# Group norm, Hankel channel product, batch norm, ReLU and residual add

A Trainium2 kernel in raw Bass, and a series of changes to it. Each change is traced through the code, then its result is given.

With 512 channels `CT` is 4, and the kernel handles image pairs, each cut into `U` = 14 column chunks. In the first pass the Vector engine counts statistics of x, Activation normalises and writes the fp16 high halves, Vector and Pool write the low halves, and the Tensor engine forms each chunk in PSUM as four "whole" blocks or, for chunks in `THREE`, six "both", "low" and "high" blocks. Activation copies "both" blocks to `both_sb`, Vector adds the halves into `y_tmp` or `y_sb` and gathers batch statistics, and chunks in `SPILLED` go to DRAM. The second pass forms the other chunks again, applies batch norm and ReLU, and adds x. Counting semaphores order the engines, and `link` makes the Vector engine wait on its own instructions.

## The inputs

The reference program's inputs, by name, type and shape:

~~~text
x: float32 [32, 512, 56, 56]
L0_conv_conv: float32 [1023, 1, 1]
L0_conv_gamma: float32 [512]
L0_conv_beta: float32 [512]
~~~

## The kernel

This version passes the check below.

~~~python
from contextlib import ExitStack
import numpy as np
import concourse.bass as bass
from concourse import mybir
F32 = mybir.dt.float32
F16 = mybir.dt.float16
ALU = mybir.AluOpType
ACT = mybir.ActivationFunctionType
AX_X = mybir.AxisListType.X
P = 128
GROUPS = 32
GN_EPS = 1e-5
BN_EPS = 1e-5
G_SCALE = 64.0
W_MAX = 1024.0
SPILLED = (3, 6, 10, 13)
THREE = (0, 2, 3, 4, 6, 7, 9, 10, 11, 13)
LO_DVE = 2
THREE2 = (1, 4, 8, 11)
STORE_LAG = 4
def conv_block_kernel(nc, x, conv, gamma, beta, group_avg, out):
    B, C, S = x.shape
    CT = C // P
    NCH = 7
    N = S // NCH
    PAIRS = B // 2
    U = 2 * NCH
    WCOLS = (2 * CT - 1) * P
    DCOLS = (CT - 1) * P
    NBANK = 7
    TAPS = conv.shape[0]
    NSP = len(SPILLED)
    FORMED = [l for l in range(U) if l not in SPILLED]
    NF = len(FORMED)
    assert NF % 2 == 0 and FORMED[:2] == [0, 1]
    NT, NT2 = len(THREE), len(THREE2)
    CH = CT // 2
    YS = 2
    YT = NSP // YS
    SPLITS = 3
    assert NSP % YS == 0 and NT % 2 == 0 and set(SPILLED) <= set(THREE)
    def blocks_of(chunks, three):
        blocks = []
        for l in chunks:
            if l in three:
                blocks += [(l, "both", 0), (l, "both", 1), (l, "low", 0), (l, "high", 0), (l, "low", 1),
                           (l, "high", 1)]
            else:
                blocks += [(l, "whole", ot) for ot in range(CT)]
        first = [[b[0] for b in blocks].index(l) for l in chunks] + [len(blocks)]
        return blocks, first
    BLOCKS, FIRST = blocks_of(range(U), THREE)
    NB = len(BLOCKS)
    BLOCKS2, FIRST2 = blocks_of(FORMED, THREE2)
    NB2 = len(BLOCKS2)
    assert NB2 % (NBANK + 1) == 0 and set(THREE2) <= set(FORMED)
    SUMS = [(0, "low", 0), (2, "high", 0), (1, "low", 1), (3, "high", 1)]
    RESULTS = []
    for l in range(U):
        if l in SPILLED:
            RESULTS.append((l, 0))
        else:
            r = FORMED.index(l) - 2
            RESULTS.append((FORMED[r], 0) if r >= 0 else (FORMED[r + NF], -1))
    PLACE = {l: q + (U if offset else 0) for q, (l, offset) in enumerate(RESULTS)}
    RELEASE = [PLACE[FORMED[r - 2]] + 1 - 2 - (U if r < 2 else 0) for r in range(NF)]
    pairs = "(j h) (t p) s -> j h p t s"
    x_v = x.rearrange(pairs, h=2, p=P)
    out_v = out.rearrange(pairs, h=2, p=P)
    y_scratch = nc.dram_tensor("y_scratch", (PAIRS, NSP, P, CT * N), F32, kind="Internal").ap()
    y_v = y_scratch.rearrange("j i p (t s) -> j i p t s", t=CT)
    hankel_src = bass.AP(conv.tensor, 0, [[1, P], [1, WCOLS]])
    conv_rows = bass.AP(conv.tensor, 0, [[0, P], [1, TAPS]])
    with ExitStack() as ctx:
        def sb(name, shape, dt=F32):
            return ctx.enter_context(nc.sbuf_tensor(name, shape, dt))
        def sem(name):
            return ctx.enter_context(nc.semaphore(name))
        xbuf = sb("xbuf", [P, 2, CT, S])
        split = sb("split", [P, SPLITS, 2, CT + CH, N], F16)
        y_sb = sb("y_sb", [P, YS, CT, N])
        work = sb("work", [P, 5 * CT * N])
        hankel = work[:, 0:WCOLS]
        diffs = work[:, WCOLS:WCOLS + 2 * DCOLS].rearrange("p (a u) -> p a u", a=2)
        taps = work[:, WCOLS + 2 * DCOLS:WCOLS + 2 * DCOLS + TAPS]
        chunks = work[:, :].rearrange("p (i t n) -> p i t n", i=5, t=CT)
        y_tmp = chunks[:, 0]
        both_sb = chunks[:, 1].rearrange("p (a t) n -> p a t n", a=2)
        x_sum = chunks[:, 2].rearrange("p (a t) n -> p a t n", a=2)
        g2 = chunks[:, 0:2]
        r2 = chunks[:, 2:4]
        x_sum2 = chunks[:, 4].rearrange("p (a t) n -> p a t n", a=2)
        w_hi = sb("w_hi", [P, WCOLS], F16)
        w_lo = sb("w_lo", [P, WCOLS], F16)
        d_hi = sb("d_hi", [P, 2, DCOLS], F16)
        d_lo = sb("d_lo", [P, 2, DCOLS], F16)
        gavg = sb("gavg", [P, P])
        gam = sb("gam", [P, CT])
        bet = sb("bet", [P, CT])
        w_scale = sb("w_scale", [P, 4])
        x_stats = sb("x_stats", [P, 2, CT, NCH, 6])
        x_mv = sb("x_mv", [P, CT, 2])
        g_mean = sb("g_mean", [P, CT])
        dev = sb("dev", [P, CT])
        dev2 = sb("dev2", [P, CT])
        g_e = sb("g_e", [P, CT])
        g_var = sb("g_var", [P, CT])
        g_std = sb("g_std", [P, CT])
        g_r = sb("g_r", [P, CT])
        g_t = sb("g_t", [P, CT])
        coef = sb("coef", [P, 2, 2, CT])
        coef_all = sb("coef_all", [P, B, 2, CT])
        y_stats = sb("y_stats", [P, CT, NCH, 6])
        y_mv = sb("y_mv", [P, CT, B, 2])
        y_mv1 = sb("y_mv1", [P, CT, 2])
        fence = sb("fence", [P, 1])
        m_stats = sb("m_stats", [P, CT, 6])
        m_mv = sb("m_mv", [P, CT, 2])
        v_sum = sb("v_sum", [P, CT])
        b_var = sb("b_var", [P, CT])
        b_std = sb("b_std", [P, CT])
        b_r = sb("b_r", [P, CT])
        b_t = sb("b_t", [P, CT])
        bn_a = sb("bn_a", [P, CT])
        bn_b = sb("bn_b", [P, CT])
        banks = [ctx.enter_context(nc.psum_tensor(f"y_ps{i}", [P, 512], F32)) for i in range(NBANK)]
        stat_ps = ctx.enter_context(nc.psum_tensor("stat_ps", [P, 512], F32))
        banks2 = banks + [stat_ps]
        conv_in = sem("conv_in")
        const_in = sem("const_in")
        x_in = [[sem(f"x_in_{h}_{k}") for k in range(NCH)] for h in range(2)]
        w_ready = sem("w_ready")
        mv_ready = sem("mv_ready")
        gm_ready = sem("gm_ready")
        ge_ready = sem("ge_ready")
        gv_ready = sem("gv_ready")
        var_ready = sem("var_ready")
        std_ready = sem("std_ready")
        coef_ready = sem("coef_ready")
        g_ready = sem("g_ready")
        hi_ready = sem("hi_ready")
        lo_ready = sem("lo_ready")
        lo1_ready = sem("lo1_ready")
        x_sum_ready = sem("x_sum_ready")
        sum_hi_ready = sem("sum_hi_ready")
        sum_lo_ready = sem("sum_lo_ready")
        y_done = sem("y_done")
        both_moved = sem("both_moved")
        y_summed = sem("y_summed")
        y_counted = sem("y_counted")
        y_out = [sem(f"y_out_{i}") for i in range(YS)]
        dve_link = sem("dve_link")
        bvar_ready = sem("bvar_ready")
        bstd_ready = sem("bstd_ready")
        bn_ready = sem("bn_ready")
        y_back = [sem(f"y_back_{i}") for i in range(YS)]
        coef2_ready = sem("coef2_ready")
        g2_ready = sem("g2_ready")
        hi2_ready = sem("hi2_ready")
        lo2_ready = sem("lo2_ready")
        y2_done = sem("y2_done")
        x_sum2_ready = sem("x_sum2_ready")
        sum_hi2_ready = sem("sum_hi2_ready")
        sum_lo2_ready = sem("sum_lo2_ready")
        relu_ready = sem("relu_ready")
        bn_summed = sem("bn_summed")
        spill_link = sem("spill_link")
        sum_ready = sem("sum_ready")
        out_done = [sem(f"out_done_{i}") for i in range(U)]
        block = ctx.enter_context(nc.Block())
        def cols(k):
            return slice(k * N, (k + 1) * N)
        @block.sync
        def _(sp):
            def at(view, i, base):
                return view[base] if type(i) is int else view[base:][i]
            def chunk(view, i, base, l):
                return at(view, i, base)[l // NCH][:, :, cols(l % NCH)]
            def load_x(i, base, l):
                h, k = l // NCH, l % NCH
                sp.dma_start(xbuf[:, h, :, cols(k)], chunk(x_v, i, base, l)).then_inc(x_in[h][k], 16)
            def store_y(i, base, l):
                spill = SPILLED.index(l)
                slot = spill % YS
                sp.wait_ge(y_summed, CT * (NT * (i + base) + THREE.index(l) + 1))
                sp.dma_start(at(y_v, i, base)[spill], y_sb[:, slot]).then_inc(y_out[slot], 16)
            for l in range(2):
                load_x(0, 0, l)
            sp.dma_start(taps, conv_rows).then_inc(conv_in, 16)
            sp.dma_start(hankel, hankel_src).then_inc(conv_in, 16)
            sp.dma_start(gavg[:, :], group_avg).then_inc(const_in, 16)
            with nc.allow_non_contiguous_dma(reason="two vectors of 512 values"):
                sp.dma_start(gam[:, :], gamma.rearrange("(t p) -> p t", p=P)).then_inc(const_in, 16)
                sp.dma_start(bet[:, :], beta.rearrange("(t p) -> p t", p=P)).then_inc(const_in, 16)
            for l in range(2, U):
                load_x(0, 0, l)
            def pair(i, base, first=False, last=False):
                for l in range(U):
                    lagged = (l - 2) % U
                    if lagged in SPILLED and not (first and l < 2):
                        store_y(i, base + (l - 2) // U, lagged)
                    sp.wait_ge(lo_ready, U * (i + base) + l + 1)
                    sp.wait_ge(lo1_ready, U * (i + base) + l + 1)
                    load_x(i, 0 if last else base + 1, l)
            pair(0, 0, first=True)
            with sp.Fori(0, PAIRS - 2) as i:
                pair(i, 1)
            pair(0, PAIRS - 1, last=True)
            for l in range(U - 2, U):
                if l in SPILLED:
                    store_y(0, PAIRS - 1, l)
            def load_y(i, base, spill):
                sp.dma_start(y_sb[:, spill % YS], at(y_v, i, base)[spill]).then_inc(y_back[spill % YS], 16)
            for slot in range(YS):
                sp.wait_ge(y_out[slot], 16 * YT * PAIRS)
                sp.wait_ge(y_counted, CT * (U * (PAIRS - 1) + SPILLED[NSP - YS + slot] + 1))
                load_y(0, 0, slot)
            def store_out(i, base, q):
                l, offset = RESULTS[q]
                sp.wait_ge(sum_ready, U * (i + base) - 2 + q + 1)
                sp.dma_start(chunk(out_v, i, base + offset, l),
                             xbuf[:, l // NCH, :, cols(l % NCH)]).then_inc(out_done[l], 16)
            def reload_x(i, base, l):
                sp.wait_ge(out_done[l], 16 * (i + base))
                load_x(i, base, l)
            def pair2(i, base, first=False, last=False):
                for q in range(U):
                    if first and q < 2:
                        continue
                    store_out(i, base, q)
                    if RESULTS[q][0] in SPILLED:
                        spill = SPILLED.index(RESULTS[q][0]) + YS
                        if spill < NSP:
                            load_y(i, base, spill)
                        elif not last:
                            load_y(i, base + 1, spill - NSP)
                    if q >= STORE_LAG and not (first and q < STORE_LAG + 2):
                        l, offset = RESULTS[q - STORE_LAG]
                        if not (last and offset == 0):
                            reload_x(i, base + offset + 1, l)
                    if q < STORE_LAG and not first:
                        l, offset = RESULTS[q - STORE_LAG + U]
                        reload_x(i, base + offset, l)
            pair2(0, 0, first=True)
            with sp.Fori(0, PAIRS - 2) as i:
                pair2(i, 1)
            pair2(0, PAIRS - 1, last=True)
            for q in range(2):
                store_out(0, PAIRS, q)
            for l in range(U):
                sp.wait_ge(out_done[l], 16 * PAIRS)
        @block.vector
        def _(dve):
            v = nc.vector
            links = [0, 0]
            def link(ins):
                links[1] += 1
                ins.then_inc(dve_link, 1)
                dve.wait_ge(dve_link, links[0] + links[1])
            def count_x(j, l):
                h, k = l // NCH, l % NCH
                dve.wait_ge(x_in[h][k], 16 * (j + 1))
                for ct in range(CT):
                    last = v.bn_stats(x_stats[:, h, ct, k, :], xbuf[:, h, ct, cols(k)])
                return last
            def pass_wait(source):
                v.tensor_copy(fence[:, :], source)
            def channel_moments(h):
                pass_wait(x_stats[:, h, 0, NCH - 1, 0:1])
                for ct in range(CT):
                    last = v.bn_aggr(x_mv[:, ct, :], x_stats[:, h, ct, :, :].rearrange("p k s -> p (k s)"))
                last.then_inc(mv_ready, 1)
            def second_moments(image):
                dve.wait_ge(gm_ready, image + 1)
                link(v.tensor_copy(g_mean[:, :], stat_ps[:, 0:CT]))
                link(v.tensor_tensor(dev[:, :], x_mv[:, :, 0], g_mean[:, :], ALU.subtract))
                link(v.tensor_tensor(dev2[:, :], dev[:, :], dev[:, :], ALU.mult))
                v.tensor_tensor(g_e[:, :], x_mv[:, :, 1], dev2[:, :], ALU.add).then_inc(ge_ready, 1)
            def variance(image):
                dve.wait_ge(gv_ready, image + 1)
                v.tensor_scalar(g_var[:, :], stat_ps[:, CT:2 * CT], GN_EPS, None, ALU.add).then_inc(var_ready, 1)
            def newton(r, t, var, std):
                link(v.reciprocal(r, std))
                link(v.tensor_tensor(t, r, r, ALU.mult))
                link(v.tensor_tensor(t, t, var, ALU.mult))
                link(v.tensor_scalar(t, t, -0.5, 1.5, ALU.mult, ALU.add))
            def coefficients(image, h):
                dve.wait_ge(std_ready, image + 1)
                newton(g_r[:, :], g_t[:, :], g_var[:, :], g_std[:, :])
                link(v.scalar_tensor_tensor(coef[:, h, 0, :], g_r[:, :], G_SCALE, g_t[:, :], ALU.mult, ALU.mult))
                link(v.scalar_tensor_tensor(coef[:, h, 1, :], g_mean[:, :], -1.0, coef[:, h, 0, :],
                                            ALU.mult, ALU.mult))
                v.tensor_copy(coef_all[:, image], coef[:, h]).then_inc(coef_ready, 1)
            def make_lo(h, k, place, n):
                dve.wait_ge(hi_ready, n + 1)
                v.tensor_tensor(split[:, place, 1, 0:LO_DVE], xbuf[:, h, 0:LO_DVE, cols(k)],
                                split[:, place, 0, 0:LO_DVE],
                                ALU.subtract).then_inc(lo_ready, 1)
            def sum_y(j, l, first):
                t = THREE.index(l)
                y = y_sb[:, SPILLED.index(l) % YS] if l in SPILLED else y_tmp
                if l in SPILLED and not (first and SPILLED.index(l) < YS):
                    spill = SPILLED.index(l)
                    dve.wait_ge(y_out[spill % YS], 16 * (YT * j + spill // YS))
                if l not in SPILLED and not (first and l == 0):
                    dve.wait_ge(y_counted, CT * (U * j + l))
                for ot, kind, row in SUMS:
                    dve.wait_ge(both_moved, CH * (NT * j + t) + row + 1)
                    block = BLOCKS.index((l, kind, row))
                    dve.wait_ge(y_done, NB * j + block + 1)
                    v.tensor_tensor(y[:, ot, :], banks[block % NBANK][:, 0:N], both_sb[:, t % 2, row, :],
                                    ALU.add).then_inc(y_summed, 1)
            def count_y(j, l):
                if l in THREE:
                    y = y_sb[:, SPILLED.index(l) % YS] if l in SPILLED else y_tmp
                    for place, (ot, _, _) in enumerate(SUMS):
                        dve.wait_ge(y_summed, CT * (NT * j + THREE.index(l)) + place + 1)
                        v.bn_stats(y_stats[:, ot, l % NCH, :], y[:, ot, :]).then_inc(y_counted, 1)
                else:
                    for ot in range(CT):
                        block = FIRST[l] + ot
                        dve.wait_ge(y_done, NB * j + block + 1)
                        v.bn_stats(y_stats[:, ot, l % NCH, :],
                                   banks[block % NBANK][:, 0:N]).then_inc(y_counted, 1)
            def image_moments(image, n):
                dve.wait_ge(y_counted, CT * (n + 1))
                pass_wait(y_stats[:, 0, NCH - 1, 0:1])
                for ot in range(CT):
                    last = v.bn_aggr(y_mv1[:, ot, :], y_stats[:, ot, :, :].rearrange("p k s -> p (k s)"))
                link(last)
                return v.tensor_copy(y_mv[:, :, image, :], y_mv1[:, :, :])
            def set_up_kernel():
                dve.wait_ge(conv_in, 32)
                link(v.tensor_reduce(w_scale[:, 0:1], taps, AX_X, ALU.max, apply_absolute_value=True))
                link(v.tensor_scalar(w_scale[:, 0:1], w_scale[:, 0:1], 1e-15, 1.0 / W_MAX, ALU.max, ALU.mult))
                link(v.reciprocal(w_scale[:, 1:2], w_scale[:, 0:1]))
                link(v.tensor_scalar(hankel, hankel, w_scale[:, 1:2], None, ALU.mult))
                v.tensor_tensor(diffs[:, 0], hankel[:, 0:DCOLS], hankel[:, CH * P:CH * P + DCOLS], ALU.subtract)
                v.tensor_tensor(diffs[:, 1], hankel[:, CT * P:CT * P + DCOLS], hankel[:, CH * P:CH * P + DCOLS],
                                ALU.subtract)
                link(v.tensor_copy(w_hi[:, :], hankel))
                link(v.tensor_copy(d_hi[:, :, :], diffs))
                v.tensor_tensor(w_lo[:, :], hankel, w_hi[:, :], ALU.subtract)
                v.tensor_tensor(d_lo[:, :, :], diffs, d_hi[:, :, :], ALU.subtract).then_inc(w_ready, 1)
                link(v.tensor_scalar(w_scale[:, 3:4], w_scale[:, 1:2], G_SCALE, None, ALU.mult))
                link(v.tensor_tensor(w_scale[:, 2:3], w_scale[:, 3:4], w_scale[:, 3:4], ALU.mult))
                link(v.tensor_scalar(w_scale[:, 2:3], w_scale[:, 2:3], BN_EPS, None, ALU.mult))
            for l in range(2):
                count_x(0, l)
            set_up_kernel()
            for l in range(2, NCH):
                last = count_x(0, l)
            link(last)
            channel_moments(0)
            second_moments(0)
            variance(0)
            coefficients(0, 0)
            links[0], links[1] = links[0] + links[1], 0
            prologue_links = links[0] - 1
            AHEAD = 11
            LAST = (NCH - 1 - AHEAD) % NCH
            PER_IMAGE = 1 + 3 + 4 + 2 + 1
            def pair(j, first=False, last=False):
                for l in range(U):
                    h, k = l // NCH, l % NCH
                    n = U * j + l
                    image = 2 * j + h
                    if k == 0:
                        links[0], links[1] = prologue_links + PER_IMAGE * image, int(first and h == 0)
                    counted = range(l + AHEAD, l + AHEAD + 1)
                    if first and l <= LAST:
                        left = U - NCH + 1
                        counted = range(NCH + left * l // (LAST + 1), NCH + left * (l + 1) // (LAST + 1))
                    if first and l <= LAST:
                        make_lo(h, k, l % SPLITS, n)
                    for c in counted:
                        if not (last and c >= U):
                            stats = count_x(j + c // U, c % U)
                            if c % NCH == NCH - 1:
                                link(stats)
                                channel_moments(c % U // NCH)
                    if not (first and l <= LAST):
                        make_lo(h, k, l % SPLITS, n)
                    ahead = not (last and h == 1)
                    behind = (l - 2) % U
                    if behind in THREE and not (first and l < 2):
                        sum_y(j + (l - 2) // U, behind, first and l >= 2)
                    if not (first and l < 2):
                        count_y(j + (l - 2) // U, behind)
                    if ahead and k == LAST + 1:
                        second_moments(image + 1)
                    if ahead and k == LAST + 2:
                        variance(image + 1)
                    if ahead and k == LAST + 3:
                        coefficients(image + 1, 1 - h)
                        assert links[1] == PER_IMAGE
                    if k == 1 and not (first and h == 0):
                        image_moments(image - 1, n - 2)
            pair(0, first=True)
            with dve.Fori(1, PAIRS - 1) as j:
                pair(j)
            pair(PAIRS - 1, last=True)
            for l in range(U - 2, U):
                if l in THREE:
                    sum_y(PAIRS - 1, l, False)
                count_y(PAIRS - 1, l)
            links[0], links[1] = prologue_links + PER_IMAGE * (B - 1) + 1, 0
            link(image_moments(B - 1, U * PAIRS - 1))
            for ot in range(CT):
                last = v.bn_stats(m_stats[:, ot, :], y_mv[:, ot, :, 0])
            link(last)
            for ot in range(CT):
                v.bn_aggr(m_mv[:, ot, :], m_stats[:, ot, :])
            link(v.tensor_reduce(v_sum[:, :], y_mv[:, :, :, 1], AX_X, ALU.add))
            link(v.scalar_tensor_tensor(b_var[:, :], v_sum[:, :], 1.0 / B, m_mv[:, :, 1], ALU.mult, ALU.add))
            v.tensor_scalar(b_var[:, :], b_var[:, :], w_scale[:, 2:3], None, ALU.add).then_inc(bvar_ready, 1)
            def batch_coefficients():
                dve.wait_ge(bstd_ready, 1)
                newton(b_r[:, :], b_t[:, :], b_var[:, :], b_std[:, :])
                dve.wait_ge(const_in, 48)
                link(v.tensor_tensor(b_r[:, :], b_r[:, :], b_t[:, :], ALU.mult))
                link(v.tensor_tensor(bn_a[:, :], b_r[:, :], gam[:, :], ALU.mult))
                link(v.tensor_tensor(b_t[:, :], m_mv[:, :, 0], bn_a[:, :], ALU.mult))
                link(v.tensor_tensor(bn_b[:, :], bet[:, :], b_t[:, :], ALU.subtract))
                v.tensor_copy(fence[:, :], bn_b[:, 0:1]).then_inc(bn_ready, 1)
            def make_lo2(r, parity):
                dve.wait_ge(hi2_ready, r + 1)
                v.tensor_tensor(split[:, parity, 1, 0:CT], g2[:, parity], split[:, parity, 0, 0:CT],
                                ALU.subtract).then_inc(lo2_ready, 1)
            def add_formed(j, l):
                h, k, r = l // NCH, l % NCH, FORMED.index(l)
                xk = xbuf[:, h, :, cols(k)]
                if l not in THREE2:
                    dve.wait_ge(relu_ready, CT * (NF * j + r + 1))
                    v.tensor_tensor(xk, xk, r2[:, r % 2], ALU.add).then_inc(sum_ready, 1)
                    return
                for place, (ot, kind, row) in enumerate(SUMS):
                    block = BLOCKS2.index((l, kind, row))
                    dve.wait_ge(relu_ready, CT * (NF * j + r) + place + 1)
                    dve.wait_ge(y2_done, NB2 * j + block + 1)
                    v.scalar_tensor_tensor(r2[:, r % 2, ot, :], banks2[block % len(banks2)][:, 0:N],
                                           bn_a[:, ot:ot + 1], r2[:, r % 2, ot, :],
                                           ALU.mult, ALU.add).then_inc(bn_summed, 1)
                dve.wait_ge(bn_summed, CT * (NT2 * j + THREE2.index(l) + 1))
                v.scalar_tensor_tensor(xk, r2[:, r % 2], 0.0, xk, ALU.max, ALU.add).then_inc(sum_ready, 1)
            def add_spilled(j, l):
                h, k, spill = l // NCH, l % NCH, SPILLED.index(l)
                slot = spill % YS
                dve.wait_ge(y_back[slot], 16 * (YT * j + spill // YS + 1))
                for ct in range(CT):
                    last = v.tensor_scalar(y_sb[:, slot, ct, :], y_sb[:, slot, ct, :], bn_a[:, ct:ct + 1],
                                           bn_b[:, ct:ct + 1], ALU.mult, ALU.add)
                last.then_inc(spill_link, 1)
                dve.wait_ge(spill_link, NSP * j + spill + 1)
                dve.wait_ge(x_in[h][k], 16 * (PAIRS + j + 1))
                v.scalar_tensor_tensor(xbuf[:, h, :, cols(k)], y_sb[:, slot], 0.0, xbuf[:, h, :, cols(k)],
                                       ALU.max, ALU.add).then_inc(sum_ready, 1)
            def pair2(j, first=False):
                for l in range(U):
                    done, offset = RESULTS[l]
                    if l in SPILLED:
                        add_spilled(j, l)
                        continue
                    r = FORMED.index(l)
                    if not (first and r < 2):
                        add_formed(j + offset, done)
                    make_lo2(NF * j + r, r % 2)
                    if first and r == 0:
                        batch_coefficients()
            pair2(0, first=True)
            with dve.Fori(1, PAIRS) as j:
                pair2(j)
            for l in FORMED[-2:]:
                add_formed(PAIRS - 1, l)
        @block.gpsimd
        def _(pool):
            p = nc.gpsimd
            def pair(j, first=False):
                for l in range(U):
                    h, k, n = l // NCH, l % NCH, U * j + l
                    if l in THREE:
                        t = THREE.index(l)
                        pool.wait_ge(g_ready, n + 1)
                        if not (first and t < 2):
                            pool.wait_ge(sum_hi_ready, NT * j + t - 1)
                        p.tensor_tensor(x_sum[:, t % 2], xbuf[:, h, 0:CH, cols(k)], xbuf[:, h, CH:, cols(k)],
                                        ALU.add).then_inc(x_sum_ready, 1)
                        pool.wait_ge(sum_hi_ready, NT * j + t + 1)
                        p.tensor_tensor(split[:, l % SPLITS, 1, CT:], x_sum[:, t % 2],
                                        split[:, l % SPLITS, 0, CT:], ALU.subtract).then_inc(sum_lo_ready, 1)
                    pool.wait_ge(hi_ready, n + 1)
                    p.tensor_tensor(split[:, l % SPLITS, 1, LO_DVE:CT], xbuf[:, h, LO_DVE:, cols(k)],
                                    split[:, l % SPLITS, 0, LO_DVE:CT], ALU.subtract).then_inc(lo1_ready, 1)
            pool.wait_ge(w_ready, 1)
            pair(0, first=True)
            with pool.Fori(1, PAIRS) as j:
                pair(j)
            def pair2(j, first=False):
                for l in THREE2:
                    r, t = FORMED.index(l), THREE2.index(l)
                    pool.wait_ge(g2_ready, NF * j + r + 1)
                    if not (first and t < 2):
                        pool.wait_ge(sum_hi2_ready, NT2 * j + t - 1)
                    p.tensor_tensor(x_sum2[:, t % 2], g2[:, r % 2, 0:CH], g2[:, r % 2, CH:],
                                    ALU.add).then_inc(x_sum2_ready, 1)
                    pool.wait_ge(sum_hi2_ready, NT2 * j + t + 1)
                    p.tensor_tensor(split[:, r % 2, 1, CT:], x_sum2[:, t % 2], split[:, r % 2, 0, CT:],
                                    ALU.subtract).then_inc(sum_lo2_ready, 1)
            pair2(0, first=True)
            with pool.Fori(1, PAIRS) as j:
                pair2(j)
        @block.scalar
        def _(act):
            a = nc.scalar
            def std(image):
                act.wait_ge(var_ready, image + 1)
                a.activation(g_std[:, :], g_var[:, :], ACT.Sqrt).then_inc(std_ready, 1)
            def normalise(j, l):
                h, k = l // NCH, l % NCH
                if k == 0:
                    act.wait_ge(coef_ready, 2 * j + h + 1)
                for ct in range(CT):
                    last = a.activation(xbuf[:, h, ct, cols(k)], xbuf[:, h, ct, cols(k)], ACT.Identity,
                                        bias=coef[:, h, 1, ct:ct + 1], scale=coef[:, h, 0, ct:ct + 1])
                last.then_inc(g_ready, 1)
            def make_hi(j, l, first):
                h, k, n = l // NCH, l % NCH, U * j + l
                if l in THREE:
                    act.wait_ge(x_sum_ready, NT * j + THREE.index(l) + 1)
                if l >= SPLITS:
                    act.wait_ge(y_done, NB * j + FIRST[l - SPLITS + 1])
                elif not first:
                    before = max(c for c in range(U) if c % SPLITS == l)
                    act.wait_ge(y_done, NB * (j - 1) + FIRST[before + 1])
                if l in THREE:
                    a.copy(split[:, l % SPLITS, 0, CT:], x_sum[:, THREE.index(l) % 2]).then_inc(sum_hi_ready, 1)
                act.wait_ge(g_ready, n + 1)
                a.copy(split[:, l % SPLITS, 0, 0:CT], xbuf[:, h, :, cols(k)]).then_inc(hi_ready, 1)
            def move_both(j, l, reused):
                t = THREE.index(l)
                if reused:
                    act.wait_ge(y_summed, CT * (NT * j + t - 1))
                for row in range(CH):
                    block = BLOCKS.index((l, "both", row))
                    act.wait_ge(y_done, NB * j + block + 1)
                    a.copy(both_sb[:, t % 2, row, :], banks[block % NBANK][:, 0:N]).then_inc(both_moved, 1)
            std(0)
            normalise(0, 0)
            def pair(j, first=False, last=False):
                for l in range(U):
                    if (l - 2) % U in THREE and not (first and l < 2):
                        move_both(j + (l - 2) // U, (l - 2) % U, not (first and THREE.index((l - 2) % U) < 2))
                    make_hi(j, l, first)
                    ahead = not (last and l >= NCH)
                    if l % NCH == 5 and ahead:
                        std(2 * j + l // NCH + 1)
                    if not (last and l == U - 1):
                        normalise(j + (l + 1) // U, (l + 1) % U)
            pair(0, first=True)
            with act.Fori(1, PAIRS - 1) as j:
                pair(j)
            pair(PAIRS - 1, last=True)
            for l in range(U - 2, U):
                if l in THREE:
                    move_both(PAIRS - 1, l, True)
            def fetch_coefficients(image, h):
                a.copy(coef[:, h], coef_all[:, image]).then_inc(coef2_ready, 1)
            def normalise2(j, l):
                h, k, r = l // NCH, l % NCH, FORMED.index(l)
                act.wait_ge(x_in[h][k], 16 * (PAIRS + j + 1))
                for ct in range(CT):
                    last = a.activation(g2[:, r % 2, ct, :], xbuf[:, h, ct, cols(k)], ACT.Identity,
                                        bias=coef[:, h, 1, ct:ct + 1], scale=coef[:, h, 0, ct:ct + 1])
                last.then_inc(g2_ready, 1)
            def make_hi2(j, l, first):
                r = FORMED.index(l)
                if l in THREE2:
                    act.wait_ge(x_sum2_ready, NT2 * j + THREE2.index(l) + 1)
                if r >= 2:
                    act.wait_ge(y2_done, NB2 * j + FIRST2[r - 1])
                elif not first:
                    act.wait_ge(y2_done, NB2 * (j - 1) + FIRST2[r - 1 + NF])
                if l in THREE2:
                    a.copy(split[:, r % 2, 0, CT:], x_sum2[:, THREE2.index(l) % 2]).then_inc(sum_hi2_ready, 1)
                act.wait_ge(g2_ready, NF * j + r + 1)
                a.copy(split[:, r % 2, 0, 0:CT], g2[:, r % 2]).then_inc(hi2_ready, 1)
            def relu(j, l, early):
                r = FORMED.index(l)
                if not early:
                    act.wait_ge(sum_ready, U * j + RELEASE[r])
                if l in THREE2:
                    tiles, func = [(ot, BLOCKS2.index((l, "both", row))) for ot, _, row in SUMS], ACT.Identity
                else:
                    tiles, func = [(ot, BLOCKS2.index((l, "whole", ot))) for ot in range(CT)], ACT.Relu
                for ot, block in tiles:
                    act.wait_ge(y2_done, NB2 * j + block + 1)
                    a.activation(r2[:, r % 2, ot, :], banks2[block % len(banks2)][:, 0:N], func,
                                 bias=bn_b[:, ot:ot + 1], scale=bn_a[:, ot:ot + 1]).then_inc(relu_ready, 1)
            def pair2(j, first=False):
                for l in FORMED:
                    h, r = l // NCH, FORMED.index(l)
                    if r == 0 or FORMED[r - 1] // NCH != h:
                        fetch_coefficients(2 * j + h, h)
                        act.wait_ge(coef2_ready, 2 * j + h + 1)
                    n = NF * j + r
                    if not (first and r < 2):
                        act.wait_ge(lo2_ready, n - 1)
                    normalise2(j, l)
                    if first and r == 2:
                        act.wait_ge(bn_ready, 1)
                    if not (first and r < 2):
                        done, offset = RESULTS[l]
                        relu(j + offset, done, first and r < 4)
                    make_hi2(j, l, first)
                    if first and r == 0:
                        act.wait_ge(bvar_ready, 1)
                        a.activation(b_std[:, :], b_var[:, :], ACT.Sqrt).then_inc(bstd_ready, 1)
            act.wait_ge(y_done, NB * PAIRS)
            act.wait_ge(y_counted, CT * U * PAIRS)
            pair2(0, first=True)
            with act.Fori(1, PAIRS) as j:
                pair2(j)
            for l in FORMED[-2:]:
                relu(PAIRS - 1, l, False)
        @block.tensor
        def _(pe):
            t = nc.tensor
            def group_means(image):
                pe.wait_ge(mv_ready, image + 1)
                t.matmul(stat_ps[:, 0:CT], gavg[:, :], x_mv[:, :, 0], start=True, stop=True).then_inc(gm_ready, 1)
            def group_variances(image):
                pe.wait_ge(ge_ready, image + 1)
                t.matmul(stat_ps[:, CT:2 * CT], gavg[:, :], g_e[:, :], start=True, stop=True).then_inc(gv_ready, 1)
            def form(ps, place, ot):
                for ct in range(CT):
                    tile = slice((ct + ot) * P, (ct + ot + 1) * P)
                    hi, lo = split[:, place, 0, ct, :], split[:, place, 1, ct, :]
                    t.matmul(ps, w_hi[:, tile], hi, start=(ct == 0), stop=False)
                    t.matmul(ps, w_hi[:, tile], lo, start=False, stop=False)
                    last = t.matmul(ps, w_lo[:, tile], hi, start=False, stop=(ct == CT - 1))
                return last
            def form_half(ps, place, kind, row):
                if kind == "both":
                    base, w = CT, [(w[:, CH * P:]) for w in (w_hi, w_lo)]
                else:
                    side = int(kind == "high")
                    base, w = side * CH, [w[:, side] for w in (d_hi, d_lo)]
                for c in range(CH):
                    tile = slice((c + row) * P, (c + row + 1) * P)
                    hi, lo = split[:, place, 0, base + c, :], split[:, place, 1, base + c, :]
                    t.matmul(ps, w[0][:, tile], hi, start=(c == 0), stop=False)
                    t.matmul(ps, w[0][:, tile], lo, start=False, stop=False)
                    last = t.matmul(ps, w[1][:, tile], hi, start=False, stop=(c == CH - 1))
                return last
            def products(j, l, first):
                pe.wait_ge(lo_ready, U * j + l + 1)
                pe.wait_ge(lo1_ready, U * j + l + 1)
                if l in THREE:
                    pe.wait_ge(sum_lo_ready, NT * j + THREE.index(l) + 1)
                for block in range(FIRST[l], FIRST[l + 1]):
                    earlier = [b for b in range(block) if b % NBANK == block % NBANK]
                    before = [b for b in range(NB) if b % NBANK == block % NBANK]
                    if earlier:
                        bank_free(j, earlier[-1])
                    elif not first:
                        bank_free(j - 1, before[-1])
                    _, kind, row = BLOCKS[block]
                    ps = banks[block % NBANK][:, 0:N]
                    place = l % SPLITS
                    mm = form(ps, place, row) if kind == "whole" else form_half(ps, place, kind, row)
                    mm.then_inc(y_done, 1)
            def bank_free(j, block):
                l, kind, row = BLOCKS[block]
                if kind == "whole":
                    pe.wait_ge(y_counted, CT * (U * j + l) + row + 1)
                elif kind == "both":
                    pe.wait_ge(both_moved, CH * (NT * j + THREE.index(l)) + row + 1)
                else:
                    place = [(kind, row) == (k, r) for _, k, r in SUMS].index(True)
                    pe.wait_ge(y_summed, CT * (NT * j + THREE.index(l)) + place + 1)
            def products2(j, r, first):
                pe.wait_ge(lo2_ready, NF * j + r + 1)
                if FORMED[r] in THREE2:
                    pe.wait_ge(sum_lo2_ready, NT2 * j + THREE2.index(FORMED[r]) + 1)
                for block in range(FIRST2[r], FIRST2[r + 1]):
                    if block >= len(banks2):
                        bank2_free(j, block - len(banks2))
                    elif not first:
                        bank2_free(j - 1, block - len(banks2) + NB2)
                    _, kind, row = BLOCKS2[block]
                    ps = banks2[block % len(banks2)][:, 0:N]
                    mm = form(ps, r % 2, row) if kind == "whole" else form_half(ps, r % 2, kind, row)
                    mm.then_inc(y2_done, 1)
            def bank2_free(j, block):
                l, kind, row = BLOCKS2[block]
                tiles = CT * (NF * j + FORMED.index(l))
                if kind == "whole":
                    pe.wait_ge(relu_ready, tiles + row + 1)
                elif kind == "both":
                    pe.wait_ge(relu_ready, tiles + 1 + max(p for p, s in enumerate(SUMS) if s[2] == row))
                else:
                    place = [(kind, row) == (k, r) for _, k, r in SUMS].index(True)
                    pe.wait_ge(bn_summed, CT * (NT2 * j + THREE2.index(l)) + place + 1)
            pe.wait_ge(const_in, 48)
            group_means(0)
            group_variances(0)
            pe.wait_ge(w_ready, 1)
            def pair(j, first=False, last=False):
                for l in range(U):
                    h, k = l // NCH, l % NCH
                    if k == 2 and not (last and h == 1):
                        group_means(2 * j + h + 1)
                    if k == 3 and not (last and h == 1):
                        group_variances(2 * j + h + 1)
                    products(j, l, first)
            pair(0, first=True)
            with pe.Fori(1, PAIRS - 1) as j:
                pair(j)
            pair(PAIRS - 1, last=True)
            pe.wait_ge(y_counted, CT * U * PAIRS)
            def pair2(j, first=False):
                for r in range(NF):
                    products2(j, r, first)
            pair2(0, first=True)
            with pe.Fori(1, PAIRS) as j:
                pair2(j)
def kernel(x, L0_conv_conv, L0_conv_gamma, L0_conv_beta):
    import concourse.bacc as bacc
    from concourse.bass_utils import run_bass_kernel_spmd
    B, C, H, W = x.shape
    members = C // GROUPS
    group_avg = np.kron(np.eye(P // members), np.full((members, members), 1.0 / members)).astype(np.float32)
    arrays = {
        "x": np.ascontiguousarray(x).reshape(B, C, H * W),
        "conv": np.ascontiguousarray(L0_conv_conv).reshape(-1),
        "gamma": np.ascontiguousarray(L0_conv_gamma),
        "beta": np.ascontiguousarray(L0_conv_beta),
        "group_avg": group_avg,
    }
    nc = bacc.Bacc("TRN2", target_bir_lowering=False, num_devices=1)
    aps = [nc.dram_tensor(n, a.shape, F32, kind="ExternalInput").ap() for n, a in arrays.items()]
    out = nc.dram_tensor("out", (B, C, H * W), F32, kind="ExternalOutput").ap()
    conv_block_kernel(nc, *aps, out)
    r = run_bass_kernel_spmd(nc, [arrays], core_ids=[0])
    return r.results[0]["out"].reshape(B, C, H, W)
~~~

## The check

Each version is built for the chip and then run in the instruction-level simulator with its race detector on. The run must end, and the outputs must be finite and agree with the reference within bounds. A version can fail by a data race (a PSUM bank conflict among them), a semaphore race, a deadlock, NaN or inf, wrong values, a read of memory that it has not written, or a refusal by the build. The simulator fills memory that was never written with NaN and refuses most reads of bytes that still belong to an earlier tile.

## Change 1, to the kernel above

~~~diff
--- before.py
+++ after.py
@@ -13,9 +13,9 @@
 BN_EPS = 1e-5
 G_SCALE = 64.0
 W_MAX = 1024.0
-SPILLED = (3, 6, 10, 13)
-THREE = (0, 2, 3, 4, 6, 7, 9, 10, 11, 13)
-LO_DVE = 2
+SPILLED = (3, 6, 9, 12)
+THREE = (1, 2, 3, 4, 5, 6, 7, 8, 9, 10, 11, 12)
+LO_DVE = 1
 THREE2 = (1, 4, 8, 11)
 STORE_LAG = 4
 def conv_block_kernel(nc, x, conv, gamma, beta, group_avg, out):
@@ -51,6 +51,11 @@
         return blocks, first
     BLOCKS, FIRST = blocks_of(range(U), THREE)
     NB = len(BLOCKS)
+    short = -NB % NBANK
+    rounds = (NB + short) // NBANK
+    BANK = [b for i in range(rounds)
+            for b in range(NBANK - ((i + 1) * short // rounds - i * short // rounds))]
+    assert len(BANK) == NB
     BLOCKS2, FIRST2 = blocks_of(FORMED, THREE2)
     NB2 = len(BLOCKS2)
     assert NB2 % (NBANK + 1) == 0 and set(THREE2) <= set(FORMED)
@@ -308,7 +313,7 @@
                     dve.wait_ge(both_moved, CH * (NT * j + t) + row + 1)
                     block = BLOCKS.index((l, kind, row))
                     dve.wait_ge(y_done, NB * j + block + 1)
-                    v.tensor_tensor(y[:, ot, :], banks[block % NBANK][:, 0:N], both_sb[:, t % 2, row, :],
+                    v.tensor_tensor(y[:, ot, :], banks[BANK[block]][:, 0:N], both_sb[:, t % 2, row, :],
                                     ALU.add).then_inc(y_summed, 1)
             def count_y(j, l):
                 if l in THREE:
@@ -321,7 +326,7 @@
                         block = FIRST[l] + ot
                         dve.wait_ge(y_done, NB * j + block + 1)
                         v.bn_stats(y_stats[:, ot, l % NCH, :],
-                                   banks[block % NBANK][:, 0:N]).then_inc(y_counted, 1)
+                                   banks[BANK[block]][:, 0:N]).then_inc(y_counted, 1)
             def image_moments(image, n):
                 dve.wait_ge(y_counted, CT * (n + 1))
                 pass_wait(y_stats[:, 0, NCH - 1, 0:1])
@@ -543,7 +548,7 @@
                 for row in range(CH):
                     block = BLOCKS.index((l, "both", row))
                     act.wait_ge(y_done, NB * j + block + 1)
-                    a.copy(both_sb[:, t % 2, row, :], banks[block % NBANK][:, 0:N]).then_inc(both_moved, 1)
+                    a.copy(both_sb[:, t % 2, row, :], banks[BANK[block]][:, 0:N]).then_inc(both_moved, 1)
             std(0)
             normalise(0, 0)
             def pair(j, first=False, last=False):
@@ -658,14 +663,14 @@
                 if l in THREE:
                     pe.wait_ge(sum_lo_ready, NT * j + THREE.index(l) + 1)
                 for block in range(FIRST[l], FIRST[l + 1]):
-                    earlier = [b for b in range(block) if b % NBANK == block % NBANK]
-                    before = [b for b in range(NB) if b % NBANK == block % NBANK]
+                    earlier = [b for b in range(block) if BANK[b] == BANK[block]]
+                    before = [b for b in range(NB) if BANK[b] == BANK[block]]
                     if earlier:
                         bank_free(j, earlier[-1])
                     elif not first:
                         bank_free(j - 1, before[-1])
                     _, kind, row = BLOCKS[block]
-                    ps = banks[block % NBANK][:, 0:N]
+                    ps = banks[BANK[block]][:, 0:N]
                     place = l % SPLITS
                     mm = form(ps, place, row) if kind == "whole" else form_half(ps, place, kind, row)
                     mm.then_inc(y_done, 1)
~~~

The change moves spilled and three-product chunks, gives Pool one more channel tile of the low halves, and assigns PSUM banks through a `BANK` table. Two things are to be checked: whether every reader in `sum_y`, `count_y` and `move_both` uses the bank that `products` wrote, and whether any two `count_x` writes of one `x_stats` slot in the first pair are ordered by a wait.

`products` writes `banks[BANK[block]]`, and `sum_y`, `count_y` and `move_both` index `BANK` with the block whose `y_done` they await. `NB` is 12*6 + 2*4 = 80, and the table has 80 entries in rounds of 7, 7 and 6. Writer and readers name one bank.

`LAST` is 2 and `left` is 8, so `counted` is 7–8, 9–11 and 12–14 for l = 0, 1, 2 of the first pair. At l = 3 `range(l + AHEAD, l + AHEAD + 1)` gives 14 again. Both calls are `count_x(1, 0)` and write `x_stats[:, 0, ct, 0, :]`.

Before the first call the Vector engine last waits on itself in `link(stats)` for chunk 13. After it comes `count_y(0, 0)`. Chunk 0 has left `THREE`, so that waits on `y_done` alone, which needs `lo_ready` >= 1. The `x_in` wait for 32 needs the same. Neither covers the first write, so the second is a data race. Both carry equal statistics of one tile, so a chip's values would not change; the check's rule is broken.

Verdict: it fails with a data race.

Result: the version failed with a data race.

~~~text
RaceCondition: Single-core race (core 0)
WRITE(x_stats) without proper synchronization with prior op WRITE(x_stats) which is DVE instruction #95, but this WRITE is only synchronized with DVE instructions through #89.
Prior Instruction I-823 : DVE BNStats wait:S[x_in_0_0]>=32 out=[dt.float32@x_stats_set:[[336, 128], [1, 6]]] in=[dt.float32@xbuf_set:[[25088, 128], [1, 448]]] 
Current Instruction I-836 : DVE BNStats wait:S[x_in_0_0]>=32 out=[dt.float32@x_stats_set:[[336, 128], [1, 6]]] in=[dt.float32@xbuf_set:[[25088, 128], [1, 448]]] 
~~~

## Change 2, to the kernel above

~~~diff
--- before.py
+++ after.py
@@ -51,6 +51,11 @@
         return blocks, first
     BLOCKS, FIRST = blocks_of(range(U), THREE)
     NB = len(BLOCKS)
+    short = -NB % NBANK
+    rounds = (NB + short) // NBANK
+    BANK = [b for i in range(rounds)
+            for b in range(NBANK - ((i + 1) * short // rounds - i * short // rounds))]
+    assert len(BANK) == NB
     BLOCKS2, FIRST2 = blocks_of(FORMED, THREE2)
     NB2 = len(BLOCKS2)
     assert NB2 % (NBANK + 1) == 0 and set(THREE2) <= set(FORMED)
@@ -308,7 +313,7 @@
                     dve.wait_ge(both_moved, CH * (NT * j + t) + row + 1)
                     block = BLOCKS.index((l, kind, row))
                     dve.wait_ge(y_done, NB * j + block + 1)
-                    v.tensor_tensor(y[:, ot, :], banks[block % NBANK][:, 0:N], both_sb[:, t % 2, row, :],
+                    v.tensor_tensor(y[:, ot, :], banks[BANK[block]][:, 0:N], both_sb[:, t % 2, row, :],
                                     ALU.add).then_inc(y_summed, 1)
             def count_y(j, l):
                 if l in THREE:
@@ -321,7 +326,7 @@
                         block = FIRST[l] + ot
                         dve.wait_ge(y_done, NB * j + block + 1)
                         v.bn_stats(y_stats[:, ot, l % NCH, :],
-                                   banks[block % NBANK][:, 0:N]).then_inc(y_counted, 1)
+                                   banks[BANK[block]][:, 0:N]).then_inc(y_counted, 1)
             def image_moments(image, n):
                 dve.wait_ge(y_counted, CT * (n + 1))
                 pass_wait(y_stats[:, 0, NCH - 1, 0:1])
@@ -369,7 +374,7 @@
                         links[0], links[1] = prologue_links + PER_IMAGE * image, int(first and h == 0)
                     counted = range(l + AHEAD, l + AHEAD + 1)
                     if first and l <= LAST:
-                        left = U - NCH + 1
+                        left = U - NCH
                         counted = range(NCH + left * l // (LAST + 1), NCH + left * (l + 1) // (LAST + 1))
                     if first and l <= LAST:
                         make_lo(h, k, l % SPLITS, n)
@@ -543,7 +548,7 @@
                 for row in range(CH):
                     block = BLOCKS.index((l, "both", row))
                     act.wait_ge(y_done, NB * j + block + 1)
-                    a.copy(both_sb[:, t % 2, row, :], banks[block % NBANK][:, 0:N]).then_inc(both_moved, 1)
+                    a.copy(both_sb[:, t % 2, row, :], banks[BANK[block]][:, 0:N]).then_inc(both_moved, 1)
             std(0)
             normalise(0, 0)
             def pair(j, first=False, last=False):
@@ -658,14 +663,14 @@
                 if l in THREE:
                     pe.wait_ge(sum_lo_ready, NT * j + THREE.index(l) + 1)
                 for block in range(FIRST[l], FIRST[l + 1]):
-                    earlier = [b for b in range(block) if b % NBANK == block % NBANK]
-                    before = [b for b in range(NB) if b % NBANK == block % NBANK]
+                    earlier = [b for b in range(block) if BANK[b] == BANK[block]]
+                    before = [b for b in range(NB) if BANK[b] == BANK[block]]
                     if earlier:
                         bank_free(j, earlier[-1])
                     elif not first:
                         bank_free(j - 1, before[-1])
                     _, kind, row = BLOCKS[block]
-                    ps = banks[block % NBANK][:, 0:N]
+                    ps = banks[BANK[block]][:, 0:N]
                     place = l % SPLITS
                     mm = form(ps, place, row) if kind == "whole" else form_half(ps, place, kind, row)
                     mm.then_inc(y_done, 1)
~~~

The change looks up first-pass PSUM banks in a `BANK` table and shortens by one the run of chunks counted early in the first pair. Two things are to be checked: whether the `counted` ranges of the first pair give `channel_moments` every chunk's `x_stats` in time, and whether `BANK` names one bank per block for `products`, its readers and the `bank_free` waits.

The prologue counts chunks 0–6. `LAST` is 2 and `left` is 7, so l = 0, 1, 2 of the first pair count 7–8, 9–10 and 11–13. Chunk 13 meets `c % NCH == NCH - 1`: `link(stats)` waits for its last `bn_stats`, and `channel_moments(1)` raises `mv_ready` to 2. `group_means(1)` needs that 2, and `second_moments(1)` follows at l = 3. There `l + AHEAD` is 14, then 15, up to 24 at l = 13, and the next pair resumes at its own chunk 11. Each chunk is counted once, before its moments.

`NB` is 10*6 + 4*4 = 76, so `short` is 1 and `rounds` 11. Only i = 10 subtracts one, which makes `BANK[b]` equal to b % 7 for all 76 blocks. `products`, `sum_y`, `count_y` and `move_both` read that entry. `earlier[-1]` or `before[-1]` is the previous block on the bank, and `bank_free` waits on its only reader: block 7 awaits `both_moved` >= 1 for block 0, and block 0 of a later pair awaits the copy of block 70. One bank per block holds throughout.

Verdict: it passes the check.

Result: the version passed the check.

## Change 3, on top of change 2

~~~diff
--- before.py
+++ after.py
@@ -13,9 +13,9 @@
 BN_EPS = 1e-5
 G_SCALE = 64.0
 W_MAX = 1024.0
-SPILLED = (3, 6, 10, 13)
-THREE = (0, 2, 3, 4, 6, 7, 9, 10, 11, 13)
-LO_DVE = 2
+SPILLED = (3, 6, 9, 12)
+THREE = (1, 2, 3, 4, 5, 6, 7, 8, 9, 10, 11, 12)
+LO_DVE = 1
 THREE2 = (1, 4, 8, 11)
 STORE_LAG = 4
 def conv_block_kernel(nc, x, conv, gamma, beta, group_avg, out):
@@ -548,7 +548,7 @@
                 for row in range(CH):
                     block = BLOCKS.index((l, "both", row))
                     act.wait_ge(y_done, NB * j + block + 1)
-                    a.copy(both_sb[:, t % 2, row, :], banks[BANK[block]][:, 0:N]).then_inc(both_moved, 1)
+                    a.copy(both_sb[:, t % 2, row, :], banks[block % NBANK][:, 0:N]).then_inc(both_moved, 1)
             std(0)
             normalise(0, 0)
             def pair(j, first=False, last=False):
~~~

The change moves the spilled and three-product chunks, shifts one channel tile of the low halves to Pool, and indexes the bank in `move_both` by `block % NBANK`. Two things are to be checked: whether `move_both` reads the bank that `products` filled for each "both" block, and whether the `both_moved` wait in `bank_free` protects the bank which that copy reads.

`NB` is now 80, and `BANK` has rounds of 7, 7 and 6: blocks 14–19 take banks 0–5 and block 20 starts at bank 0. Chunk 0 has four blocks and the next ones six, so the "both" blocks of chunks 1, 2 and 3 are 4, 5, 10, 11, 16 and 17, where `block % NBANK` agrees. Chunk 4 starts at block 22. `products` fills `banks[2]`, but `move_both` reads `banks[1]`, which holds block 21, chunk 3's "high" row 1.

`bank_free` for block 22 guards bank 2, so its `both_moved` wait protects nothing in bank 1. The Vector engine reads bank 1 in `sum_y(0, 3)`, the addition that brings `y_summed` to 12. Activation's copy waits for `y_done` >= 23 and `y_summed` >= 8; block 22 needs `lo_ready` >= 5, and Activation's earlier `std(1)` needs `var_ready` >= 2, both from l = 4, before that addition at l = 5. Nothing orders the two reads. The Trainium skill's PSUM page says two engines reading one bank and quadrant together collide and can get wrong data. The copy also takes the wrong product, but the unordered access is met before outputs are compared.

Verdict: it fails with a data race.

Result: the version failed with a data race.

~~~text
PsumBankConflict: PSUM bank conflict (core 0): Activation READ(y_ps1) and the earlier DVE READ(y_ps1) both use PSUM bank 1, partitions 0-31, and nothing orders them: the earlier instruction is DVE instruction #138 and engine Activation is only synchronized with DVE instructions through #129. Two engines may not access one 2048-byte PSUM bank within the same 32-partition quadrant at the same time, reads included and whether or not their bytes overlap (here partitions 0-127 on DVE and 0-127 on Activation): the bank is one single-ported RAM per partition and the hardware does not arbitrate. On trn2 the NEFF runs to completion and NRT reports TRAINIUM_NC_ERROR_TYPE_PSUM_COLLISION (NRT_EXEC_COMPLETED_WITH_ERR, code 1004), a colliding read can return corrupted data and a colliding Activation or DVE write is mostly dropped; measured for every pairing of a PE write, an Activation read or write and a DVE read or write in one block, clean across quadrants and across banks. Order the two with a semaphore wait, or put them on different banks. (neuron-cc's scheduler fences such pairs, in a pass concourse does not run; Tile serializes the accesses to each PSUM bank.)
[cut]
~~~

## Change 4, on top of change 2

~~~diff
--- before.py
+++ after.py
@@ -13,8 +13,8 @@
 BN_EPS = 1e-5
 G_SCALE = 64.0
 W_MAX = 1024.0
-SPILLED = (3, 6, 10, 13)
-THREE = (0, 2, 3, 4, 6, 7, 9, 10, 11, 13)
+SPILLED = (3, 6, 9, 12)
+THREE = (1, 2, 3, 5, 6, 7, 9, 10, 11, 12)
 LO_DVE = 2
 THREE2 = (1, 4, 8, 11)
 STORE_LAG = 4
@@ -384,18 +384,18 @@
                             if c % NCH == NCH - 1:
                                 link(stats)
                                 channel_moments(c % U // NCH)
+                    ahead = not (last and h == 1)
+                    behind = (l - 2) % U
+                    if ahead and k == LAST + 3:
+                        variance(image + 1)
+                    if behind in THREE and not (first and l < 2):
+                        sum_y(j + (l - 2) // U, behind, first and l >= 2)
                     if not (first and l <= LAST):
                         make_lo(h, k, l % SPLITS, n)
-                    ahead = not (last and h == 1)
-                    behind = (l - 2) % U
-                    if behind in THREE and not (first and l < 2):
-                        sum_y(j + (l - 2) // U, behind, first and l >= 2)
                     if not (first and l < 2):
                         count_y(j + (l - 2) // U, behind)
                     if ahead and k == LAST + 1:
                         second_moments(image + 1)
-                    if ahead and k == LAST + 2:
-                        variance(image + 1)
                     if ahead and k == LAST + 3:
                         coefficients(image + 1, 1 - h)
                         assert links[1] == PER_IMAGE
@@ -657,12 +657,14 @@
                     t.matmul(ps, w[0][:, tile], lo, start=False, stop=False)
                     last = t.matmul(ps, w[1][:, tile], hi, start=False, stop=(c == CH - 1))
                 return last
-            def products(j, l, first):
+            def products(j, l, first, next_image):
                 pe.wait_ge(lo_ready, U * j + l + 1)
                 pe.wait_ge(lo1_ready, U * j + l + 1)
                 if l in THREE:
                     pe.wait_ge(sum_lo_ready, NT * j + THREE.index(l) + 1)
                 for block in range(FIRST[l], FIRST[l + 1]):
+                    if block == FIRST[l] + 2 and next_image is not None:
+                        group_variances(next_image)
                     earlier = [b for b in range(block) if BANK[b] == BANK[block]]
                     before = [b for b in range(NB) if BANK[b] == BANK[block]]
                     if earlier:
@@ -715,9 +717,7 @@
                     h, k = l // NCH, l % NCH
                     if k == 2 and not (last and h == 1):
                         group_means(2 * j + h + 1)
-                    if k == 3 and not (last and h == 1):
-                        group_variances(2 * j + h + 1)
-                    products(j, l, first)
+                    products(j, l, first, 2 * j + h + 1 if k == 3 and not (last and h == 1) else None)
             pair(0, first=True)
             with pe.Fori(1, PAIRS - 1) as j:
                 pair(j)
~~~

The change moves spilled and three-product chunks, puts `sum_y` before `make_lo`, delays `variance`, and issues `group_variances` inside `products`. Two things are to be checked: whether `variance` can get `gv_ready` when `group_variances` follows two blocks with their own `bank_free` waits, and whether `sum_y` ahead of `make_lo` leaves no cycle through `both_moved`, `y_done`, `y_out` and `lo_ready`.

`variance(1)`, at Vector l = 5, waits for `gv_ready` >= 2. Before `group_variances(1)`, `products` issues blocks 16 and 17. `NB` is 76, so `BANK` is block % 7. Block 16 follows block 9, chunk 1's "high" row 1: `y_summed` >= 4, from Vector l = 3. Block 17 follows block 10, chunk 2's "both" row 0: `both_moved` >= 3, Activation's first work at l = 4. `lo_ready` >= 4 and `ge_ready` >= 2 come from Vector l = 3. At l = 10, blocks 54 and 55 need chunk 8 counted (Vector l = 10) and chunk 9 moved (Activation l = 11); `variance` stands at l = 12. It is always reachable.

At l, `sum_y` handles chunk l - 2. Its `both_moved` comes before Activation's `make_hi` of chunk l, and its `y_done` needs that chunk's low halves (`lo_ready`, `lo1_ready`, `sum_lo_ready`) and `bank_free`. Six blocks never revisit a bank within a chunk, so `bank_free` concerns earlier chunks, read by l - 1. For chunk 9, `y_out[0]` awaits chunk 3's store, issued after `lo_ready` through chunk 4. Nothing here needs `make_lo` of chunk l, so no cycle closes.

Verdict: it passes the check.

Result: the version passed the check.
